# A change to a kernel

A Trainium2 kernel in raw Bass. Each change is traced through the code before it is run; then its result is given, and at the end why.

## The inputs

From the reference program:

~~~python
kernel_name = 'mk_seq_postln_d2_jaxref_r8_f1b02a'
~~~

The reference program's inputs, by name, type and shape:

~~~text
L0_attn_x: float32 [4, 1024, 128]
L0_attn_mask: int32 [4, 256]
L0_attn_Wq: float32 [128, 128]
L0_attn_bq: float32 [128]
L0_attn_Wk: float32 [128, 128]
L0_attn_bk: float32 [128]
L0_attn_Wv: float32 [128, 128]
L0_attn_bv: float32 [128]
L0_attn_Wo: float32 [128, 128]
L0_attn_bo: float32 [128]
L0_ffn_Wq: float32 [128, 2560]
L0_ffn_Wkv: float32 [128, 5120]
L0_ffn_Ws: float32 [128, 40]
L0_ffn_Wd: float32 [128, 40]
L0_ffn_Wo: float32 [64, 640]
L1_attn_Wq: float32 [128, 128]
L1_attn_bq: float32 [128]
L1_attn_Wk: float32 [128, 128]
L1_attn_bk: float32 [128]
L1_attn_Wv: float32 [128, 128]
L1_attn_bv: float32 [128]
L1_attn_Wo: float32 [128, 128]
L1_attn_bo: float32 [128]
L1_ffn_w_r: float32 [128, 1]
L1_ffn_b_r: float32 [1]
L1_ffn_W1: float32 [128, 512]
L1_ffn_b1: float32 [512]
L1_ffn_W2: float32 [512, 128]
L1_ffn_b2: float32 [128]
~~~

## The kernel

This version passes the check below. Parts that the changes do not touch are left out, as marked.

~~~python
import concourse.bass as bass
from concourse import mybir
from contextlib import ExitStack, nullcontext
F32 = mybir.dt.float32
F32R = mybir.dt.float32r
BF16 = mybir.dt.bfloat16
I32 = mybir.dt.int32
ALU = mybir.AluOpType
ACT = mybir.ActivationFunctionType
AX = mybir.AxisListType
P = 128
B, T, D = 4, 1024, 128
NT = T // P
# ... lines 14 to 113 left out
def linear_thirds(nc, x_dram, out, ps, ident, I, place, signals):
    ctx = ExitStack()
    with ctx:
# ... lines 117 to 143 left out
        def pieces_at(b, j):
            if j == 0:
                return [("den", b, 0)]
            if j == 2 and b:
                return [("project", b - 1, 0), ("project", b - 1, 1)]
# ... lines 149 to 157 left out
        order += [("project", B - 1, 0), ("project", B - 1, 1)]
        index = {piece: n for n, piece in enumerate(order)}
        by_dve = ("den", "project")
# ... lines 161 to 186 left out
        def _(pool):
            def residual(b):
# ... lines 189 to 191 left out
                if b >= 2:
                    pool.wait_ge(used_dve, reads(index["project", b - 2, 1])[1])
# ... lines 194 to 223 left out
        def _(act):
# ... lines 225 to 253 left out
            for b in range(B):
                for j in range(NJ):
                    for kind, of, half in pieces_at(b, j):
                        if kind not in by_dve:
                            piece(index[kind, of, half], kind, of, half)
# ... lines 259 to 261 left out
        def _(pe):
            def piece(n, kind, b, half):
# ... lines 264 to 288 left out
                elif kind == "project":
# ... lines 290 to 311 left out
            for b in range(B):
                for j in range(NJ):
# ... lines 314 to 325 left out
                    for kind, of, half in pieces_at(b, j):
                        piece(index[kind, of, half], kind, of, half)
            for half in range(2):
                piece(index["project", B - 1, half], "project", B - 1, half)
        @block.vector
        def _(dve):
# ... lines 332 to 366 left out
            def values(b):
# ... lines 368 to 370 left out
                if b:
                    dve.wait_ge(filled, index["project", b - 1, 1] + 1)
                nc.vector.tensor_tensor(vals[:, :], num_b, rden[:, :], ALU.mult).then_inc(vals_rdy, 1)
            def add_residual(b, half):
                n = index["project", b, half]
# ... lines 376 to 381 left out
            def moment_parts(b):
# ... lines 383 to 386 left out
                dve.wait_ge(*reads(index["project", b, 1]))
# ... lines 388 to 426 left out
            dve.wait_ge(*reads(index["project", B - 1, 1]))
# ... lines 428 to 430 left out
def switch_attention(nc, x, out, ps, ident, I, place, signals, past, lead, recips, with_max, tag):
    NH, E, DH, TOP = 8, 5, 64, 3
    ED = E * DH
    U = 2 * NT
# ... lines 435 to 439 left out
    with ctx:
# ... lines 441 to 456 left out
        psum = sb("psum", [P, 2, T])
        acc = sb("acc", [P, HALF])
        z = [sb("z0", [P, NT, E, DH]), None]
        assert lead is None or lead.needs_later <= nc.sbuf_base
        z[1] = sb("z1", [P, NT, E, DH])
        picked = sb("picked", [P, 2, NT, NH * E])
        wo = sb("wo", [P, 3, D])
        ones = sb("ones", [P, P])
        xT = sb("xT", [P, T])
        o = sb("o", [P, NT, DH])
        sums = o[:, 0:4, :].rearrange("p t d -> p (t d)")
        share = sb("share", [P, NT, E, DH])
        zT = sb("zT", [P, 3, HALF])
        yT = zT[:, 0, :]
        y = xT[:, :].rearrange("p (t c) -> p t c", t=NT)
        stats, mv, rs, tmp = sb("stats", [P, NT, 6]), sb("mv", [P, NT, 2]), sb("rs", [P, NT]), sb("tmp", [P, 2, NT])
        shift = sb("shift", [P, NT])
        if with_max:
            mx, neg_max = sb("mx", [P, NT]), sb("neg_max", [1, T])
            max_ps, max_rdy, neg_ps, neg_rdy = map(sem, ("max_ps", "max", "neg_ps", "neg"))
        w_in, wo_in, clear = sem("w_in"), sem("wo_in"), sem("clear")
        raw_in = sem("raw_in")
        w_high, w_low = sem("w_high"), sem("w_low")
        xT_ps, xT_sb, x_high, x_low, gate_ps, gate_exp = map(sem, ("xT_ps", "xT_sb", "x_high", "x_low", "gate_ps", "gate_exp"))
        proj_ps, mult, tok_rdy = map(sem, ("proj_ps", "mult", "tok_rdy"))
        turn_ps, sides_rdy = map(sem, ("turn_ps", "sides"))
        score_ps, exp_rdy, pv_done, psum_rdy = map(sem, ("score_ps", "exp", "pv", "psum_rdy"))
        sum_sb, sumT_ps = map(sem, ("sum_sb", "sumT_ps"))
        acc_sb, sum_ps, recip_rdy, accT_ps, o_rdy = map(sem, ("acc_sb", "sum_ps", "recip_rdy", "accT_ps", "o_rdy"))
        share_rdy, zT_ps, zT_sb, y_rdy, steps = map(sem, ("share_rdy", "zT_ps", "zT_sb", "y_rdy", "steps"))
        z_rdy = [sem("z_rdy0"), sem("z_rdy1")]
        norm_steps = sem("norm_steps")
        moments, newton, normed, z_last = map(sem, ("moments", "newton", "normed", "z_last"))
        proj_b = [ps[:, 0, :], ps[:, 1, :], ps[:, 6, :], ps[:, 7, :]]
        turn_b, acc_b = ps[:, 2, :], ps[:, 3, :]
        last_b = [ps[:, 2 + k, :] for k in range(6)] + [ps[:, k, :] for k in range(4)]
        sum_b = ps[:, 1, 0:2 * P]
        score_b = [ps[:, i:i + 2, :].rearrange("p a n -> p (a n)") for i in (4, 6)]
        MULT0, TOK0, EXP0, PV0, PSUM0, SUM0 = 2, 2, 2, 4, NT - 1, 2
        ACC0 = ACCT0 = SUMT0 = O0 = SHARE0 = Z0 = ZT0 = 1
        SHARES = NT * E
        SIDES = 4
        MOMENT_STEPS, NEWTON_STEPS = 2 * NT + 2, 14
        GATE_STEPS = 2 + 4 + 2 * (E - 1) + 4 + 1 + 4
# ... lines 501 to 506 stand in the diff
            for b in range(B):
                body(b, b == 0, b == B - 1)
        def run_periods(eng, period):
            def batch(b, first, last):
                for h in range(NH):
                    period(b * NH + h, b, h, h % 2,
                           before=(b - 1, NH - 1) if h == 0 else (b, h - 1),
                           ahead=(h + 2) % NH,
                           start=first and h == 0,
                           has_next=not (last and h == NH - 1),
                           projecting=not (last and h >= NH - 2),
                           splitting=not (last and h + 3 >= NH),
                           slots=slots_of(b, h, first, last),
                           norm_last=not first,
                           gates_next=not last)
            batches(eng, batch)
        def lead_pieces(n, p):
            return () if lead is None else lead.AT.get((n - (B * NH - 2), p), ())
        def last_z(half):
            return probs[:, 2 * half:2 * half + 2, :].rearrange("p a n -> p (a n)")[:, 0:3 * HALF].rearrange("p (k n) -> p k n", k=3)
        def last_y(half):
            return psum[:, half, 0:HALF]
        SLOTS = ("2A", "2B", "3A", "3B")
        def slots_of(b, h, first, last):
            if h == 0 and not last:
                return {slot: ("prepare", b + 1, k) for k, slot in enumerate(SLOTS)}
            if 1 <= h <= 3 and not first:
                return {slot: ("out", b - 1, k) for slot, k in zip(SLOTS, range(4 * (h - 1), min(4 * h, OUT_STEPS)))}
            return {}
        def copies_before(b, k):
            return Z_COPIES * b + k - k // 5
        block = ctx.enter_context(place)
        @block.sync
        def _(sp):
            sp.dma_start(wg[:, 0:NH * E], I["L0_ffn_Ws"]).then_inc(w_in, 16)
            sp.dma_start(wg[:, NH * E:], I["L0_ffn_Wd"]).then_inc(w_in, 16)
            def weights(n, h):
                if n:
                    sp.wait_ge(w_low, n)
                sp.dma_start(raw_w[:, :, :], I["L0_ffn_W"][h]).then_inc(raw_in, 16)
            for n in range(2):
                weights(n, n)
            for e in range(E):
                at = DH * (e % 2)
# ... lines 551 to 557 left out
            if lead is not None:
                sp.wait_ge(proj_ps, U * B * NH)
# ... lines 560 to 563 left out
        def _(pool):
# ... lines 565 to 574 left out
            def add_probs(n, par, i):
                pool.wait_ge(exp_rdy, EXP0 + NT * n + i + 1)
# ... lines 577 to 592 left out
            def period(n, b, h, par, before, ahead, start, has_next, projecting, splitting, slots, norm_last, gates_next):
# ... lines 594 to 619 left out
            if lead is not None:
                pool.wait_ge(proj_ps, U * B * NH)
# ... lines 622 to 625 left out
        def _(act):
            nc.scalar.preload_act_table(ACT.Exp)
            act.sem_inc(exp_rdy, EXP0)
            act.sem_inc(acc_sb, ACC0)
            act.sem_inc(share_rdy, SHARE0)
            def high_weights(n, par):
                act.wait_ge(raw_in, 16 * (n + 1))
                if not (isinstance(n, int) and n < 2):
                    act.wait_ge(proj_ps, U * (n - 1))
# ... lines 635 to 642 left out
            def gate_exps(b, r):
                act.wait_ge(gate_ps, 2 * b + r + 1)
                if not (isinstance(b, int) and b == 0):
                    act.wait_ge(steps, GATE_STEPS * b)
                nc.scalar.activation(gate[:, 4 * r:4 * r + 4, :], turn_b[:, 0:4 * NG * E].rearrange("p (t c) -> p t c", t=4), ACT.Exp, scale=-1.0).then_inc(gate_exp, 1)
            def split_x(b):
                act.wait_ge(xT_sb, 2 * b + 2)
                if b >= 2:
                    act.wait_ge(proj_ps, U * NH * (b - 1))
                for lo, hi in HALVES:
                    nc.scalar.copy(xh[:, b % 2, lo:hi], xT[:, lo:hi]).then_inc(x_high, 1)
            def copy_keys(n, par):
                act.wait_ge(turn_ps, 2 * n + 1)
                nc.scalar.copy(kk[:, par, 0, :], turn_b).then_inc(sides_rdy, 1)
                nc.scalar.copy(kk[0:DH, par, 1, :], turn_b[DH:P, :]).then_inc(sides_rdy, 1)
                nc.scalar.copy(kk[DH:P, par, 1, :], turn_b[0:DH, :]).then_inc(sides_rdy, 1)
            def copy_queries(n, par):
                act.wait_ge(turn_ps, 2 * n + 2)
                nc.scalar.copy(qq[:, par, :], turn_b).then_inc(sides_rdy, 1)
            def copy_acc(n):
                act.wait_ge(pv_done, PV0 + NT * (n + 1))
                act.wait_ge(accT_ps, ACCT0 + n)
                nc.scalar.copy(acc[:, :], acc_b).then_inc(acc_sb, 1)
            def gated_share(n, b, h, ts):
                if ts[0] == 0:
                    act.wait_ge(o_rdy, O0 + n + 1)
                    if h == 0:
                        act.wait_ge(zT_ps, ZT0 + OUT_STEPS * max(b - 1, 0))
                if ts[0] % 4 == 0:
                    act.wait_ge(z_rdy[ts[0] // 4], Z0 + n)
                for t in ts:
                    dst = z[b % 2][:, t, :, :] if h == 0 else share[:, t, :, :]
                    for e in range(E):
                        nc.scalar.activation(dst[:, e, :], o[:, t, :], ACT.Copy, scale=picked[:, b % 2, t, h * E + e:h * E + e + 1]).then_inc(share_rdy, 1)
            def copy_sums(n):
                act.wait_ge(sum_ps, SUM0 + n + 1)
                act.wait_ge(sumT_ps, SUMT0 + n)
                nc.scalar.copy(sums, sum_b).then_inc(sum_sb, 1)
            def finish_norm(b):
                act.wait_ge(newton, NEWTON_STEPS * (b + 1))
                for t in range(NT):
                    nc.scalar.activation(out[:, b * NT + t, :], y[:, t, :], ACT.Identity, bias=shift[:, t:t + 1], scale=rs[:, t:t + 1]).then_inc(normed, 1)
            def copy_out(b, k):
                if k % 5 == 4:
                    return
                act.wait_ge(zT_ps, ZT0 + OUT_STEPS * b + k + 1)
                if k % 5 == 3:
                    nc.scalar.copy(yT, turn_b).then_inc(zT_sb, 1)
                else:
                    n_rows = min(P, ED - k % 5 * P)
                    nc.scalar.copy(zT[0:n_rows, k % 5, :], turn_b[0:n_rows, :]).then_inc(zT_sb, 1)
            def probabilities(n, i):
                act.wait_ge(score_ps, NT * n + i + 1)
                act.wait_ge(pv_done, PV0 + NT * n + i - 3)
                act.wait_ge(psum_rdy, PSUM0 + (NT - 1) * n + (max(i - 4, 1) if i >= 4 else i - 3))
                nc.scalar.activation(probs[:, i % 4, :], score_b[i % 2], ACT.Exp).then_inc(exp_rdy, 1)
            def copy_slot(slots, name):
                if name in slots:
                    kind, b, k = slots[name]
                    if kind == "out":
                        copy_out(b, k)
                    elif k < 2:
                        turned_x(b, k)
                    else:
# ... lines 707 to 713 stand in the diff
                    for i in (2 * p, 2 * p + 1):
                        probabilities(n, i)
                        if p >= 2 and not start:
                            gated_share(n - 1, *before, (2 * i - 8, 2 * i - 7))
# ... lines 718 to 724 stand in the diff
                    if p == 1 and h == 7 and norm_last:
                        finish_norm(b - 1)
                    if p == 1 and splitting:
# ... lines 728 to 733 stand in the diff
                gate_exps(0, r)
            split_x(0)
            for n in range(2):
                high_weights(n, n)
            high_weights(2, 0)
            copy_keys(0, 0)
            copy_queries(0, 0)
            run_periods(act, period)
            last_n = B * NH - 1
            copy_acc(last_n)
            copy_sums(last_n)
            for k in range(6 if lead is None else 0):
                act.wait_ge(zT_ps, ZT0 + OUT_STEPS * (B - 1) + k + 1)
                n_rows = min(P, ED - k % 3 * P)
                nc.scalar.copy(last_z(k // 3)[0:n_rows, k % 3, :], last_b[k][0:n_rows, :]).then_inc(zT_sb, 1)
            for half in range(2 if lead is None else 0):
                act.wait_ge(zT_ps, ZT0 + OUT_STEPS * (B - 1) + 7 + half)
                nc.scalar.copy(last_y(half), last_b[6 + half]).then_inc(zT_sb, 1)
        @block.tensor
        def _(pe):
            pe.sem_inc(pv_done, PV0)
            pe.sem_inc(sum_ps, SUM0)
            pe.sem_inc(sumT_ps, SUMT0)
            pe.sem_inc(accT_ps, ACCT0)
            pe.sem_inc(zT_ps, ZT0)
            def prepare(b, k):
                r = k % 2
                if k == 2:
                    pe.wait_ge(xT_sb, 2 * b + 2)
                    pe.wait_ge(w_in, 16 * 2)
                for j in range(4):
                    t = 4 * r + j
                    if k < 2:
                        last = nc.tensor.transpose(turn_b[:, j * P:(j + 1) * P], x[:, b * NT + t, :], ident[:, :])
                    else:
                        last = nc.tensor.matmul(turn_b[:, j * NG * E:(j + 1) * NG * E], xT[:, t * P:(t + 1) * P], wg[:, :], start=True, stop=True)
                last.then_inc(xT_ps if k < 2 else gate_ps, 1)
            def prepared(b, k):
                pe.wait_ge(xT_sb if k < 2 else gate_exp, 2 * b + k % 2 + 1)
            def project(n, par, t, x_of, new_x):
                if t == 0:
                    pe.wait_ge(w_low, n + 1)
                if t % 4 == 0 and new_x:
                    pe.wait_ge(x_low, 2 * x_of + t // 4 + 1)
                for j in range(2):
                    u = 2 * t + j
# ... lines 780 to 787 stand in the diff
            def turn_keys(n):
                pe.wait_ge(tok_rdy, TOK0 + NT * (n + 1))
                pe.wait_ge(sides_rdy, SIDES * n)
                pe.wait_ge(o_rdy, O0 + max(n - 2, 0))
                turn(n, 1)
            def turn_queries(n):
                pe.wait_ge(sides_rdy, SIDES * n + 3)
                turn(n, 0)
            def turn(n, j):
                for p in range(NT // 2):
                    last = nc.tensor.transpose(turn_b[:, p * P:(p + 1) * P], tok[:, n % 4, j, 2 * p:2 * p + 2, :].rearrange("p a d -> p (a d)"), ident[:, :])
                last.then_inc(turn_ps, 1)
            def scores(n, par, i, has_next):
# ... lines 801 to 807 stand in the diff
                pe.wait_ge(exp_rdy, EXP0 + NT * n + i - 1)
                for side, (lo, hi) in enumerate(HALVES):
                    rows = slice(DH * side, DH * side + DH)
                    last = nc.tensor.matmul(score_b[i % 2][:, lo:hi], kk[rows, par, (side + i) % 2, i // 2 * P:(i // 2 + 1) * P], qq[rows, par, :], start=True, stop=not with_max)
                if with_max:
                    for lo, hi in HALVES:
                        last = nc.tensor.matmul(score_b[i % 2][:, lo:hi], ones[0:1, :], neg_max[:, lo:hi], start=False, stop=True)
                last.then_inc(score_ps, 1)
            def query_max(n, par, has_next):
                pe.wait_ge(exp_rdy, EXP0 + NT * n)
                for qt in range(NT):
                    if qt >= 2:
                        pe.wait_ge(max_rdy, NT * n + qt - 1)
                    rows = slice(DH * (qt // 4), DH * (qt // 4) + DH)
                    for part, (lo, hi) in enumerate(HALVES):
                        last = nc.tensor.matmul(score_b[qt % 2][:, lo:hi], qq[rows, par, qt % 4 * P:(qt % 4 + 1) * P], kk[rows, par, part, :], start=True, stop=True)
                    last.then_inc(max_ps, 1)
                pe.wait_ge(max_rdy, NT * (n + 1))
                if has_next:
                    pe.wait_ge(sides_rdy, SIDES * (n + 1) + 3)
                for half in range(2):
                    if half:
                        pe.wait_ge(neg_rdy, 2 * n + 1)
                    for j in range(4):
                        last = nc.tensor.matmul(turn_b[0:1, j * P:(j + 1) * P], mx[:, 4 * half + j:4 * half + j + 1], ident[:, :], start=True, stop=True)
                    last.then_inc(neg_ps, 1)
                pe.wait_ge(neg_rdy, 2 * n + 2)
            def products(n, par, i):
                pe.wait_ge(exp_rdy, EXP0 + NT * n + i + 1)
                if i == 0:
                    pe.wait_ge(acc_sb, ACC0 + n)
                for half, (lo, hi) in enumerate(HALVES):
                    last = nc.tensor.matmul(acc_b[DH * half:DH * half + DH, :], tok[:, n % 4, 2, i, :], probs[:, i % 4, lo:hi], start=(i == 0), stop=(i == NT - 1))
                last.then_inc(pv_done, 1)
            def sum_probs(n, par):
                pe.wait_ge(psum_rdy, PSUM0 + (NT - 1) * (n + 1))
                pe.wait_ge(mult, MULT0 + min(U * (n + 3) + 4, U * B * NH))
                for j in range(4):
                    last = nc.tensor.matmul(sum_b[32 * j:32 * j + 32, :], ones[:, 0:32], psum[:, par, j * 2 * P:(j + 1) * 2 * P], start=True, stop=True)
                last.then_inc(sum_ps, 1)
            def turn_sums(n):
                pe.wait_ge(sum_sb, n + 1)
                for j in range(2):
                    last = nc.tensor.transpose(turn_b[:, j * P:(j + 1) * P], sums[:, j * P:(j + 1) * P], ident[:, :])
                last.then_inc(sumT_ps, 1)
# ... lines 853 to 857 left out
                last.then_inc(accT_ps, 1)
            def project_out_step(b, k):
                half, kind = k // 5, k % 5
                if k == 0:
                    for part in range(2):
                        pe.wait_ge(z_rdy[part], Z0 + NH * (b + 1))
                if kind < 3:
                    n_rows = min(P, ED - kind * P)
                    for j in range(4):
                        flat = z[b % 2][:, 4 * half + j, :, :].rearrange("p e d -> p (e d)")
                        last = nc.tensor.transpose(turn_b[0:n_rows, j * P:(j + 1) * P], flat[:, kind * P:kind * P + n_rows], ident[:, :])
                elif kind == 3:
                    pe.wait_ge(wo_in, 16 * E)
                    for c in range(3):
                        n_rows = min(P, ED - c * P)
                        last = nc.tensor.matmul(turn_b, wo[0:n_rows, c, :], zT[0:n_rows, c, :], start=(c == 0), stop=(c == 2))
                else:
                    for j in range(4):
                        last = nc.tensor.transpose(turn_b[:, j * P:(j + 1) * P], yT[:, j * P:(j + 1) * P], ident[:, :])
                last.then_inc(zT_ps, 1)
            def out_left(b, k):
                if k % 5 == 0:
                    pe.wait_ge(y_rdy, 2 * b + k // 5)
                pe.wait_ge(zT_sb, copies_before(b, k))
            def slot(slots, name, n):
                if name in slots:
                    kind, b, k = slots[name]
                    if name == next(iter(slots)):
                        pe.wait_ge(o_rdy, O0 + n)
                        pe.wait_ge(sides_rdy, SIDES * (n + 2))
                    elif kind == "prepare":
                        prepared(b, k - 1)
                    if kind == "out":
                        out_left(b, k)
                    if kind == "prepare":
                        prepare(b, k)
                    else:
                        project_out_step(b, k)
            def slots_left(n, b, h):
                if h == 1 and b < B - 1:
                    prepared(b + 1, 3)
                if 2 <= h <= 4 and b > 0:
                    out_left(b - 1, min(4 * (h - 1), OUT_STEPS))
            def period(n, b, h, par, before, ahead, start, has_next, projecting, splitting, slots, norm_last, gates_next):
# ... lines 902 to 910 stand in the diff
                        if has_next:
                            pe.wait_ge(sides_rdy, SIDES * (n + 2))
                        turn_sums(n - 1)
                    if p >= 2:
                        slot(slots, f"{p}A", n)
                    for i in steps:
                        scores(n, par, i, has_next)
                    if p or not start:
                        for i in steps:
# ... lines 920 to 926 stand in the diff
                    if p >= 2:
                        slot(slots, f"{p}B", n)
                    for k in lead_pieces(n, p):
                        if k == 0:
# ... lines 931 to 942 stand in the diff
            run_periods(pe, period)
            last_n = B * NH - 1
            for i in (NT - 2, NT - 1):
                products(last_n, last_n % 2, i)
            sum_probs(last_n, last_n % 2)
            turn_sums(last_n)
            turn_acc(last_n)
            if lead is not None:
                pe.wait_ge(wo_in, 16 * E)
                return
            pe.wait_ge(o_rdy, O0 + B * NH)
            pe.wait_ge(mult, MULT0 + U * B * NH)
            pe.wait_ge(exp_rdy, EXP0 + NT * B * NH)
            pe.wait_ge(wo_in, 16 * E)
            for k in range(6):
                half, c = k // 3, k % 3
                n_rows = min(P, ED - c * P)
                if c == 0:
                    pe.wait_ge(z_last, ED // DH * 4 * (half + 1))
                for j in range(4):
                    flat = z[(B - 1) % 2][:, 4 * half + j, :, :].rearrange("p e d -> p (e d)")
                    last = nc.tensor.transpose(last_b[k][0:n_rows, j * P:(j + 1) * P], flat[:, c * P:c * P + n_rows], ident[:, :])
                last.then_inc(zT_ps, 1)
            for half in range(2):
                pe.wait_ge(zT_sb, Z_COPIES * (B - 1) + 3 * half + 3)
                for c in range(3):
                    n_rows = min(P, ED - c * P)
                    last = nc.tensor.matmul(last_b[6 + half], wo[0:n_rows, c, :], last_z(half)[0:n_rows, c, :], start=(c == 0), stop=(c == 2))
                last.then_inc(zT_ps, 1)
            for half in range(2):
                pe.wait_ge(zT_sb, Z_COPIES * (B - 1) + 7 + half)
                for j in range(4):
                    last = nc.tensor.transpose(last_b[8 + half][:, j * P:(j + 1) * P], last_y(half)[:, j * P:(j + 1) * P], ident[:, :])
                last.then_inc(zT_ps, 1)
        @block.vector
        def _(dve):
            dve.sem_inc(mult, MULT0)
            dve.sem_inc(tok_rdy, TOK0)
            dve.sem_inc(o_rdy, O0)
            def split_x(b):
                for r, (lo, hi) in enumerate(HALVES):
                    dve.wait_ge(x_high, 2 * b + r + 1)
                    nc.vector.tensor_tensor(xl[:, b % 2, lo:hi], xT[:, lo:hi], xh[:, b % 2, lo:hi].bitcast(F32), ALU.subtract).then_inc(x_low, 1)
            def gate_parts(b):
                st = Steps(dve, steps, GATE_STEPS * b)
# ... lines 988 to 1025 left out
            def gate_part(n, b, h, t, j):
                if j == 0:
                    dve.wait_ge(tok_rdy, TOK0 + NT * n + t - 1)
                u = 2 * t + j
                dve.wait_ge(proj_ps, U * n + u + 1)
                g = g15[:, b % 2, t, h, :, :]
                shape = lambda a: a.rearrange("p (j d e) -> p j d e", j=3, e=E)
                nc.vector.tensor_tensor(shape(gated[:, t % 2, j, :]), shape(proj_b[u % WAYS][:, 0:HALF_W]),
                                        g.unsqueeze(2).broadcast_to([P, 3, HD2, E]), ALU.mult).then_inc(mult, 1)
            def sum_experts(n, t):
                dve.wait_ge(mult, MULT0 + U * n + 2 * t + 2)
                if t == 0:
                    dve.wait_ge(pv_done, PV0 + NT * max(n - 3, 0))
                nc.vector.tensor_reduce(tok[:, n % 4, :, t, :].rearrange("p j (f d) -> p f j d", f=2), gated[:, t % 2, :, :].rearrange("p f (j d e) -> p f j d e", j=3, e=E), AX.X, ALU.add).then_inc(tok_rdy, 1)
# ... lines 1040 to 1048 left out
            def finish_slot(slots, name):
                if name in slots:
                    kind, b, k = slots[name]
# ... lines 1052 to 1066 left out
                    for t in range(4 * half, 4 * half + 4):
                        st.done(nc.vector.bn_stats(stats[:, t, :], y[:, t, :]))
                    yield
                st.settle()
                for t in range(NT):
                    st.done(nc.vector.bn_aggr(mv[:, t, :], stats[:, t, :]))
                yield
                st.settle()
                st.link(nc.vector.tensor_scalar(tmp[:, 0, :], mv[:, :, 1], LN_EPS, None, ALU.add))
                st.done(nc.vector.tensor_scalar(rs[:, :].bitcast(I32), tmp[:, 0, :].bitcast(I32), -0.5, float(0x5F3759DF), ALU.mult, ALU.add))
                assert st.n == MOMENT_STEPS, st.n
                yield
            def last_shares(n):
                for half in range(2):
                    dve.wait_ge(z_rdy[half], Z0 + n)
                dve.wait_ge(o_rdy, O0 + n + 1)
                b, h = n // NH, n % NH
                for t in range(NT):
                    for e in range(E):
                        nc.vector.scalar_tensor_tensor(z[b % 2][:, t, e, :], o[:, t, :], picked[:, b % 2, t, h * E + e:h * E + e + 1], z[b % 2][:, t, e, :], ALU.mult, ALU.add).then_inc(z_last, 1)
            def last_norm(b):
                dve.wait_ge(normed, NT * b)
                dve.wait_ge(newton, NEWTON_STEPS * b)
                for half in range(2):
                    dve.wait_ge(zT_ps, ZT0 + OUT_STEPS * b + 9 + half)
                    some = slice(4 * half, 4 * half + 4)
                    nc.vector.tensor_tensor(y[:, some, :], last_b[8 + half].rearrange("p (t c) -> p t c", t=4), x[:, b * NT + 4 * half:b * NT + 4 * half + 4, :], ALU.add).then_inc(y_rdy, 1)
                dve.wait_ge(y_rdy, 2 * b + 2)
                st = Steps(dve, norm_steps)
                layer_norm(nc, st, y, out[:, b * NT:(b + 1) * NT, :], stats, mv, rs, tmp)
                st.settle()
            def max_rows(n):
                for qt in range(NT):
                    dve.wait_ge(max_ps, NT * n + qt + 1)
                    nc.vector.reduce_max(mx[:, qt:qt + 1], score_b[qt % 2], AX.X).then_inc(max_rdy, 1)
                for half, (lo, hi) in enumerate(HALVES):
                    dve.wait_ge(neg_ps, 2 * n + half + 1)
                    nc.vector.tensor_scalar(neg_max[:, lo:hi], turn_b[0:1, :], -1.0, None, ALU.mult).then_inc(neg_rdy, 1)
            def period(n, b, h, par, before, ahead, start, has_next, projecting, splitting, slots, norm_last, gates_next):
                if gates_next and h == 1:
                    waiting["gates"] = gate_parts(b + 1)
                if norm_last and h == 4:
                    waiting["norm"] = moment_parts(b - 1)
                for p in range(NT // 2):
                    steps = (2 * p, 2 * p + 1)
# ... lines 1112 to 1120 stand in the diff
                        reciprocals(n - 1)
                    if p >= 2:
# ... lines 1123 to 1130 stand in the diff
                        next(waiting["gates"], None)
                        if h < 5:
                            next(waiting["gates"], None)
                    if norm_last and h in (4, 5) and p % 2:
                        next(waiting["norm"])
                    for k in lead_pieces(n, p):
                        lead.take(dve, k)
                if gates_next and h == 5:
                    for _ in waiting["gates"]:
                        pass
            waiting = {}
            dve.wait_ge(clear, 2)
# ... lines 1143 to 1153 stand in the diff
            normalize(last_n)
            last_shares(last_n)
            if lead is None:
                last_norm(B - 1)
    return ExpertTail(nc=nc, x=x, out=out, ident=ident, z=z[(B - 1) % 2], zT=zT, wo=wo, y=y, norm_tiles=(stats, mv, rs, tmp),
                      o_rdy=o_rdy, z_last=z_last, normed=normed, newton=newton, norm_steps=norm_steps,
                      counts={"o": O0 + B * NH, "z": SHARES, "normed": NT * (B - 1), "newton": NEWTON_STEPS * (B - 1)},
                      rows=[min(P, ED - c * P) for c in range(3)])
def rotary_attention(nc, x, out, ps, ident, I, place, signals, tag):
    G = 4
    NG = H // G
    STEPS = G // 2 * NT
    BS = NG * STEPS
    NP = H // 2
    Z_PIECES = [(kind, half) for half in range(2) for kind in ("turn_out", "project_out")]
    X_PIECES = ([("turn_x", 0), ("turn_x", 1)] + [(kind, half) for kinds in (("q", "q_sw"), ("k", "k_sw")) for half in range(2) for kind in kinds]
                + [("v", 0), ("v", 1)])
    NZ, NX = len(Z_PIECES), len(X_PIECES)
    TURN = 4
    Z_AT, NORM_AT, X_AT = 5, 9, 14
    with_max = True
    ctx = ExitStack()
    with ctx:
        sb = lambda name, shape, dt=F32: ctx.enter_context(nc.sbuf_tensor(tag + name, shape, dt))
        sem = signals.names(tag)
        wq, wk, wv, wo, wq_sw, wk_sw = (sb(n, [P, D]) for n in ("wq", "wk", "wv", "wo", "wq_sw", "wk_sw"))
        rows = sb("rows", [1, 6, D])
        b_col = sb("b_col", [P, 4])
        b_all = sb("b_all", [P, 2, D])
        cos, sin = sb("cos", [P, T]), sb("sin", [P, T])
        ones = sb("ones", [1, P])
        xs, xT, xb = sb("xs", [P, NT, D]), sb("xT", [P, T]), sb("xb", [P, NT, D])
        rot, part = sb("rot", [P, HALF]), sb("part", [P, HALF])
        split = sb("split", [P, 4, T], F32R)
        keys = sb("keys", [P, 2, T], F32R)
        qpad = sb("qpad", [P, 2, G, T], F32R)
        v = sb("v", [P, B * NT, D])
        vg = sb("vg", [P, 2, NT, G, 32])
        probs = sb("probs", [P, 2, 2, T])
        acc = sb("acc", [P, 2, HALF])
        ao, aoT = sb("ao", [P, NT, D]), sb("aoT", [P, T])
        y = sb("y", [P, NT, D])
        stats, mv, rs, tmp = sb("stats", [P, NT, 6]), sb("mv", [P, NT, 2]), sb("rs", [P, NT]), sb("tmp", [P, 2, NT])
        recips, ok, good, total = sb("recips", [P, B * H * NT]), sb("ok", [P, B * H * NT]), sb("good", [P, 1]), sb("total", [1, 1])
# ... lines 1198 to 1205 left out
        score_ps, exp_rdy, pv_done, acc_sb, accT_ps, recip_rdy, ao_rdy, norm_steps = map(sem, ("score_ps", "exp", "pv", "acc_sb", "accT_ps", "recip_rdy", "ao_rdy", "norm_steps"))
# ... lines 1207 to 1302 left out
        def _(act):
            act.sem_inc(exp_rdy, ONE)
            nc.scalar.preload_act_table(ACT.Exp)
            with act.Fori(0, B * NP) as pair:
                for kt in range(NT):
                    step = pair * NT + kt
                    act.wait_ge(pv_done, ONE + VC - 1 + step)
                    for s in range(2):
                        act.wait_ge(score_ps, ONE + SC + 2 * step + s + 1)
                        nc.scalar.activation(probs[:, kt % 2, s, :], score_b[s], ACT.Exp, scale=float(HD) ** -0.5).then_inc(exp_rdy, 1)
        @block.tensor
        def _(pe):
# ... lines 1315 to 1369 left out
            def scores(b, i, first, pieces_before):
# ... lines 1371 to 1375 left out
                if with_max and kt == 0:
                    pe.wait_ge(exp_rdy, ONE + 2 * step)
# ... lines 1378 to 1380 left out
                for s in range(2):
                    hh = 2 * pp + s
                    if not (first and i == 0):
                        pe.wait_ge(exp_rdy, ONE + 2 * step + s - 1)
# ... lines 1385 to 1389 left out
            def products(b, i):
                par, pp, kt, pair = i // STEPS % 2, i // NT % (G // 2), i % NT, i // NT
                pe.wait_ge(exp_rdy, ONE + 2 * (b * BS + i) + 2)
# ... lines 1393 to 1520 left out
class ExpertTail:
    PIECES = [("turn", half, c) for half in range(2) for c in range(3)]
    PIECES = PIECES[0:3] + [("project", 0, None)] + PIECES[3:6] + [("project", 1, None)]
# ... lines 1524 to 1626 left out
        G, par = self.G, g % 2
# ... lines 1628 to 1684 left out
def rotary_led(nc, x, ps, ident, place, signals, lead, tail, ahead, recips, flag, tag):
# ... lines 1686 to 1699 left out
    with ctx:
# ... lines 1701 to 1718 left out
        score_ps, exp_rdy, pv_done, acc_sb, accT_ps, recip_rdy, ao_rdy, norm_steps = map(sem, ("score_ps", "exp", "pv", "acc_sb", "accT_ps", "recip_rdy", "ao_rdy", "norm_steps"))
# ... lines 1720 to 1745 left out
        def _(sp):
# ... lines 1747 to 1762 left out
            ahead(sp)
# ... lines 1764 to 1783 left out
        def _(act):
            act.sem_inc(exp_rdy, ONE)
            for step in range(B * BS):
                act.wait_ge(pv_done, ONE + STEPS - 3 + step)
                for c in range(2):
                    u = 2 * step + c
                    act.wait_ge(score_ps, ONE + SC + u + 1)
                    nc.scalar.activation(probs[:, step % 4, c, :, :], unit_b[u % NU], ACT.Exp, scale=float(HD) ** -0.5).then_inc(exp_rdy, 1)
        @block.tensor
        def _(pe):
# ... lines 1794 to 1820 left out
            def score_unit(step, c):
# ... lines 1822 to 1828 left out
                if u >= NU:
                    pe.wait_ge(exp_rdy, ONE + u - NU + 1)
# ... lines 1831 to 1834 left out
            def products(b, i):
                par, pp, kt, pair = i // STEPS % 2, i // NT % (G // 2), i % NT, i // NT
                pe.wait_ge(exp_rdy, ONE + 2 * (b * BS + i) + 2)
# ... lines 1838 to 2426 left out
~~~

## The check

Each version is built for the chip and then run in the instruction-level simulator with its race detector on. The run must end, and the outputs must be finite and agree with the reference within bounds. A version can fail by a data race, a semaphore race, a deadlock, NaN or inf, wrong values, a read of memory that it has not written, or a refusal by the build. The simulator fills memory that was never written with NaN and refuses most reads of bytes that still belong to an earlier tile.

## Change 1, to the kernel above

~~~diff
--- before.py
+++ after.py
@@ -501,6 +501,12 @@
         OUT_STEPS = 10
         Z_COPIES = 8
         WAYS = len(proj_b)
+        def tiles_at(n, p):
+            if n:
+                return [(n + 2, t) for t in (2 * p, 2 * p + 1)]
+            return [(1 + p // 2, 4 * (p % 2) + t) for t in range(4)]
+        def units_by(n, p):
+            return min(U * (n + 2) + 4 * (p + 1) if n else U + 8 * (p + 1), U * B * NH)
         def picked_of(b, h):
             return picked[:, b % 2, :, h * E:(h + 1) * E]
         def batches(eng, body):
@@ -707,7 +713,7 @@
                         gate_exps(b, k - 2)
             def period(n, b, h, par, before, ahead, start, has_next, projecting, splitting, slots, norm_last, gates_next):
                 for p in range(NT // 2):
-                    if p == 0 and has_next:
+                    if p == 0 and has_next and not start:
                         copy_keys(n + 1, 1 - par)
                     if p >= 2:
                         copy_slot(slots, f"{p}A")
@@ -718,7 +724,7 @@
                     if p == 0 and not start:
                         copy_acc(n - 1)
                         copy_sums(n - 1)
-                    if p == 0 and has_next:
+                    if p == 0 and has_next and not start:
                         copy_queries(n + 1, 1 - par)
                     if p == 0 and h == 1 and gates_next:
                         split_x(b + 1)
@@ -728,6 +734,9 @@
                         high_weights(n + 3, 1 - par)
                     if p >= 2:
                         copy_slot(slots, f"{p}B")
+                if start:
+                    copy_keys(1, 1)
+                    copy_queries(1, 1)
             for r in range(2):
                 turned_x(0, r)
             for r in range(2):
@@ -780,8 +789,8 @@
                     pe.wait_ge(mult, MULT0 + max(U * n + u - WAYS + 1, 0))
                     if t == 2 and j == 1 and n >= 3:
                         pe.wait_ge(sum_sb, n - 2)
-                    if u % WAYS >= 2 and n >= 2:
-                        pe.wait_ge(exp_rdy, EXP0 + NT * (n - 2) + t - 1)
+                    if u % WAYS >= 2 and n >= 1:
+                        pe.wait_ge(exp_rdy, EXP0 + (NT * (n - 2) + t - 1 if n > 2 else 2 * (2 * n - 2 + t // 4)))
                     for i, (a, part) in enumerate(((xh, 0), (xl, 0), (xh, 1))):
                         last = nc.tensor.matmul(proj_b[u % WAYS][:, 0:HALF_W], a[:, x_of % 2, t * P:(t + 1) * P], w[:, par, part, j, :], start=(i == 0), stop=(i == 2))
                     last.then_inc(proj_ps, 1)
@@ -801,7 +810,7 @@
                 if i == 0:
                     pe.wait_ge(sides_rdy, SIDES * (n + 1))
                 if i % 2 or i == 0 and with_max:
-                    pe.wait_ge(mult, MULT0 + min(U * (n + 2) + 4 * (i // 2 + 1), U * B * NH))
+                    pe.wait_ge(mult, MULT0 + units_by(n, i // 2))
                 if i == 0:
                     if with_max:
                         query_max(n, par, has_next)
@@ -902,9 +911,9 @@
                 for p in range(NT // 2):
                     steps = (2 * p, 2 * p + 1)
                     if projecting:
-                        for t in steps:
-                            project(n + 2, par, t, b + 1 if h >= NH - 2 else b, h == NH - 2)
-                    if p == 0 and has_next:
+                        for of, t in tiles_at(n, p):
+                            project(of, of % 2, t, b + 1 if h >= NH - 2 else b, h == NH - 2)
+                    if p == 0 and has_next and not start:
                         slots_left(n, b, h)
                         turn_keys(n + 1)
                     if p == 1 and not start:
@@ -920,7 +929,7 @@
                             products(*((n, par, i - 2) if p else (n - 1, 1 - par, NT - 2 + i)))
                     if p == 0 and not start:
                         sum_probs(n - 1, 1 - par)
-                    if p == 0 and has_next:
+                    if p == 0 and has_next and not start:
                         turn_queries(n + 1)
                     if p == 1 and not start:
                         turn_acc(n - 1)
@@ -931,12 +940,15 @@
                             pe.wait_ge(mult, MULT0 + U * B * NH)
                             pe.wait_ge(normed, NT)
                         lead.multiply(pe, k)
+                if start:
+                    slots_left(n, b, 1)
+                    turn_keys(1)
+                    turn_queries(1)
             for k in range(4):
                 prepare(0, k)
                 prepared(0, k)
-            for n in range(2):
-                for t in range(NT):
-                    project(n, n, t, 0, True)
+            for t in range(NT):
+                project(0, 0, t, 0, True)
             pe.wait_ge(clear, 2)
             turn_keys(0)
             turn_queries(0)
@@ -1112,9 +1124,9 @@
                     if p == 2 and not start:
                         normalize(n - 1)
                     if projecting:
-                        for t in steps:
+                        for of, t in tiles_at(n, p)[0:2]:
                             for j in range(2):
-                                gate_part(n + 2, b + 1 if h >= NH - 2 else b, ahead, t, j)
+                                gate_part(of, b + 1 if h >= NH - 2 else b, of % NH, t, j)
                     if p == 0 and with_max:
                         max_rows(n)
                     if p == 1 and not start:
@@ -1123,8 +1135,12 @@
                         finish_slot(slots, f"{p}A")
                         finish_slot(slots, f"{p - 1}B")
                     if projecting:
-                        for t in steps:
-                            sum_experts(n + 2, t)
+                        for of, t in tiles_at(n, p)[0:2]:
+                            sum_experts(of, t)
+                        for of, t in tiles_at(n, p)[2:]:
+                            for j in range(2):
+                                gate_part(of, b, of % NH, t, j)
+                            sum_experts(of, t)
                     if gates_next and h == 1 and p == 2:
                         split_x(b + 1)
                     if gates_next and (2 <= h <= 5 or h == 1 and p == 3):
@@ -1143,11 +1159,10 @@
             split_x(0)
             for _ in gate_parts(0):
                 pass
-            for n in range(2):
-                for t in range(NT):
-                    for j in range(2):
-                        gate_part(n, 0, n, t, j)
-                    sum_experts(n, t)
+            for t in range(NT):
+                for j in range(2):
+                    gate_part(0, 0, 0, t, j)
+                sum_experts(0, t)
             run_periods(dve, period)
             last_n = B * NH - 1
             reciprocals(last_n)
~~~

### Trace

1. Hunks in diff order.
- `tiles_at` and `units_by` are new: tile lists and the matching `mult` count.
- Activation `period`: `copy_keys`/`copy_queries` of head n+1 (`turn_b` bank 2 to `kk`, `qq`; `sides_rdy`) skip the start period. They are placed after its loop as `copy_keys(1, 1)`, `copy_queries(1, 1)`.
- PE `project`: the `exp_rdy` guard of banks 6 and 7 now starts at n >= 1, with a new formula.
- PE `scores`: the `mult` threshold uses `units_by`.
- PE `period`: projected tiles come from `tiles_at`; `slots_left`, `turn_keys`, `turn_queries` leave p == 0 of the start period and come after its loop.
- PE preamble: only head 0 is projected.
- - Vector `period`: `gate_part`/`sum_experts` follow `tiles_at`, the gate parts of the first two tiles before `max_rows`, the rest after. The Vector preamble handles head 0 only.

2. Tile coverage. U = 2*NT = 16. In period 0, p=0 gives (1, 0..3), p=1 (1, 4..7), p=2 (2, 0..3), p=3 (2, 4..7). Period 1 gives (3, 0..1) at p=0. With head 0 in the preamble, every head is projected once and in order. `units_by(0, p)` is 24, 32, 40, 48; `units_by(1, 0)` is 48+4 = 52. The last projecting period reaches the cap U*B*NH = 512. The counts agree with the units.

3. Are banks 6 and 7 protected against a pending exp? `score_b[1]` and `proj_b[2:4]` share them, and odd t uses them. For n=1 the new wait is EXP0 + 2*(t//4): 0 for t=1,3, and 2 for t=5,7 at p=1, which covers exp i=1. For n=2 it is 4 at p=2 and 6 at p=3, covering i=3 and i=5. For n=3, t=1 it is 8, all of head 0. In the other direction, `scores` at odd i waits for `units_by`. Both directions hold.

4. Does `project` outrun the Vector readers? Unit u waits for `mult` at MULT0+16n+u-3. For head 1, u=7 that is MULT0+20, which the first two tiles' four gate parts supply. `gated[t % 2]` for tile 2 needs `tok_rdy` TOK0+8+1, supplied by `sum_experts(1, 0)`, issued before it. Without the max, this chain moves.

5. With the max on, is the order still live? `scores` at i=0 waits for MULT0+24. The Vector queue at p=0 has issued only gate parts up to MULT0+20 when it reaches `max_rows(0)`, whose first wait is `max_ps` >= 1. `max_ps` rises only in `query_max`, after PE's wait for 24. That is a cycle for any run with `with_max` true. The calls of `switch_attention` are left out, so which value executes is not printed. This fault is conditional.

6. Weights. `project(1)` needs `w_low` 2 and `project(2)` needs 3. The Activation preamble runs `high_weights(2, 0)` after `proj_ps` >= 16, which head 0 alone gives. `high_weights(3, 1)` at p == 1 of period 0 waits for `proj_ps` >= 32; PE projects (1, 4..7) at the start of p=1, before `scores(0, par, 2)`, so 32 is reachable. The Pool half that raises `w_low` is left out. Nothing printed makes these waits circular.

7. `x_low` for head 1: `new_x` is now false there, since h is 0. `project(0)` had already waited for counts 1 and 2 in the same PE queue, so batch 0's x is complete.

8. The delayed turn. Who still counts on head 1's sides during period 0? Every PE wait on `sides_rdy` needs listing:
- `turn_keys(n)`: SIDES*n. For n=1 that is 4, met by head 0's copies.
- `turn_queries(1)`: 4+3 = 7, met by `copy_keys(1, 1)`, for which Activation waits on `turn_ps` >= 3 from `turn_keys(1)`. The moved pair pairs up by itself.
- `scores`, i=0: 4*(n+1) = 4 in period 0.
- `if p == 1 and not start`: skipped in period 0.
- `slot`: `pe.wait_ge(sides_rdy, SIDES * (n + 2))` when `name == next(iter(slots))`.

9. Does that last wait execute in period 0? `slots_of(0, 0, True, False)` satisfies `if h == 0 and not last` and returns 2A, 2B, 3A, 3B as ("prepare", 1, 0..3). B is 4, so `last` is false. At p=2 PE calls `slot(slots, "2A", 0)`; 2A is the first key, so PE waits for o_rdy >= O0, met by the pre-increment, and then for `sides_rdy` >= 4*2 = 8. The diff leaves `slot` unchanged.

10. What value can `sides_rdy` have there? The printed increments are three in `copy_keys` and one in `copy_queries`. The preamble's head 0 calls give 4, consistent with `scores(0)` waiting for 4. The next four come from `copy_keys(1, 1)` and `copy_queries(1, 1)`, which now stand after Activation's period 0 loop. They need `turn_ps` >= 3 and 4. `turn_ps` is 2 after head 0, and the next increment is in `turn_keys(1)`, after PE's period 0 loop and so behind the blocked wait in the same queue.

11. Can Activation at least reach those copies? No. In p=2 it does `copy_slot` for 2A, `turned_x(1, 0)`, which depends on the prepare PE has not issued; its wait is in left-out lines. Even past that, `probabilities(0, 4)` waits for `score_ps` >= 5, and PE issues `scores(0, par, 4)` only after slot 2A. Before the change, `turn_keys(1)` and `turn_queries(1)` ran at p == 0, so 8 was reached before p=2. Now PE holds the wait for 8 and the increments to 8 need PE to go on.

12. Does anything fail before p=2? Steps 3, 4, 6 and 7 found ordered accesses for p=0 and p=1. The end-of-period `slots_left(n, b, 1)` waits for `gate_exp` >= 4, which would follow the fourth prepare, but is never reached.

13. Weighing. The `sides_rdy` cycle at slot 2A of period 0 does not depend on `with_max` or timing, and meets every run of this function. The `max_rows` cycle, where `with_max` is true, would stop the start period even earlier, and is the same kind of failure. The forecast is a deadlock: PE waiting for `sides_rdy` 8 with the count at 4.

Verdict before the run: it deadlocks (chance of passing: 2 in 100).

### Result

The version deadlocked.

~~~text
DeadlockException: Deadlock detected!
simulate(): machine quiescent with 23 timeline(s) still parked — deadlock:
  Core 0: ACT waits for PE, PE waits for ACT.
  The program has branches, so an instruction said to be still to come may never run.
  Core 0: ACT is stuck at I-2935 (EventSemaphore, just before kernel.py:648): b_xT_ps (Sem144) is 2 and must be >= 3. PE I-7497 (Matmult, kernel.py:776) would add 1, but comes 3 instructions after I-7494, where PE is stuck; 5 more instructions would add to it.
  Core 0: PE is stuck at I-7494 (Matmult, kernel.py:776): b_sides (Sem154) is 4 and must
~~~

## Trying a fix

Steps 8 to 11 found this fault: PE, stuck at line 776 with b_sides at 4, is at slot 2A's wait for 8 (the target is cut off); ACT wants b_xT_ps 3 from that prepare. Only head 0's copies precede it. Step 5's max_rows order and query_max's wait for 7 need mending too.

~~~diff
--- before.py
+++ after.py
@@ -833,5 +833,5 @@
                     last.then_inc(max_ps, 1)
                 pe.wait_ge(max_rdy, NT * (n + 1))
-                if has_next:
+                if has_next and n:
                     pe.wait_ge(sides_rdy, SIDES * (n + 1) + 3)
                 for half in range(2):
@@ -894,5 +894,5 @@
                     if name == next(iter(slots)):
                         pe.wait_ge(o_rdy, O0 + n)
-                        pe.wait_ge(sides_rdy, SIDES * (n + 2))
+                        pe.wait_ge(sides_rdy, SIDES * (n + 2 if n else 1))
                     elif kind == "prepare":
                         prepared(b, k - 1)
@@ -1128,6 +1128,4 @@
                             for j in range(2):
                                 gate_part(of, b + 1 if h >= NH - 2 else b, of % NH, t, j)
-                    if p == 0 and with_max:
-                        max_rows(n)
                     if p == 1 and not start:
                         reciprocals(n - 1)
@@ -1142,4 +1140,6 @@
                                 gate_part(of, b, of % NH, t, j)
                             sum_experts(of, t)
+                    if p == 0 and with_max:
+                        max_rows(n)
                     if gates_next and h == 1 and p == 2:
                         split_x(b + 1)
~~~

Head 0's four copies free turn_b, so 4 suffices at slot 2A; prepared(1, 3) then guards the delayed turn of head 1. With the max, all gate parts up to MULT0 + 24 now precede max_rows, and the later sums wait only for products of earlier periods. The remaining risk is in left-out lines, such as the Pool period or finish_slot, that may count on the old order. No space or semaphore total changes, so a pass is likely. Chance of passing: 84 in 100.

The patched version passed the check.

The run confirms that 4 suffices at slot 2A, and the patch cures the fault with the delayed turn kept; the patched version was not run on a chip. The edits in `query_max` and of the `max_rows` order were not shown to run. The latter puts sums before `max_rows` in every projecting period. The forecast's "wait only for products" is false: `sum_experts` also has `dve.wait_ge(mult, ...)`. The forecast named left-out Pool and `finish_slot` lines as open.

## Why change 1 failed

The rule comes from the code: an increment queued behind a wait that needs it never comes. Before the change, the turn and the copies of head 1 ran at p == 0, so the count reached 8 before slot 2A. A chip would hang too, because each engine runs its own instruction stream and no other increment is printed.

The trace in hindsight. Steps 9 to 11 decided it. Step 8 says "Every PE wait on `sides_rdy` needs listing", but its list omits the one in `query_max`, SIDES*(0+1)+3 = 7 in period 0 when `with_max` is true. Step 13's "meets every run of this function" is too wide: with `with_max` true, step 5's cycle stops PE at p == 0. That PE reached p == 2 shows that `with_max` was false in the stuck call, so step 5's cycle was not what stopped it. The kernel before the change lacks that cycle: `mult` is already MULT0+32 from the preamble, and p == 0 adds 4 to meet 36. The patched version meets MULT0+24 by putting all four tiles' gate parts before `max_rows(0)`. Steps 6 and 11 rested partly on left-out lines; the message bears out step 11's reading of `turned_x`.

To carry over. When a software pipeline's start period defers a stage, list every wait on the semaphores that the stage raises, those in unchanged helpers such as `slot` and `query_max` included, and check that each threshold is reached by increments that do not themselves depend on the wait.
